# A change to a kernel

A Trainium2 kernel in raw Bass. Each change is traced through the code before it is run; then its result is given, and at the end why.

## The reference

~~~python
import numpy as np
import jax
import jax.numpy as jnp
def _softmax(x, axis=-1):
    return jax.nn.softmax(x, axis=axis)
def _gelu(x):
    return jax.nn.gelu(x, approximate=True)
def _silu(x):
    return jax.nn.silu(x)
def _sigmoid(x):
    return jax.nn.sigmoid(x)
def _layernorm(x, axis=-1, eps=1e-5):
    m = jnp.mean(x, axis=axis, keepdims=True)
    v = jnp.var(x, axis=axis, keepdims=True)
    return (x - m) / jnp.sqrt(v + eps)
def _scatter_add(tgt, idx, src, axis=0):
    return tgt.at[idx].add(src)
def _segment_sum(src, seg, n):
    return jax.ops.segment_sum(src, seg, n)
kernel_name = 'mk_adj_resnorm_d1_adj_256_fcae62'
def setup_inputs(seed: int = 0):
    np.random.seed(seed)
    _w = jnp.asarray
    def _rec_inputs():
        import jax
        import jax.numpy as jnp
        _gk = jax.random.key(seed)
        x = -0.0002928 + 1 * jax.random.normal(jax.random.fold_in(_gk, 1), (8, 2048, 256), jnp.float32)
        _a = jax.random.bernoulli(jax.random.fold_in(_gk, 2), 0.015625, (8, 2048, 2048))
        _a = jnp.logical_or(_a, jnp.swapaxes(_a, -1, -2))
        _a = jnp.logical_or(_a, jnp.eye(2048, dtype=bool))
        adj = _a.astype(jnp.int32)
        return x, adj
    x, adj = _rec_inputs()
    def _L0_gnn_setup():
        import jax, jax.numpy as jnp
        import numpy as np
        ALPHA = 0.2
        NEG_INF = -9000000000000000.0
        key = jax.random.key(seed)
        k1, k2, k3, k4 = jax.random.split(key, 4)
        B, N, D = (8, 2048, 256)
        h = jax.random.normal(k1, (B, N, D), dtype=jnp.float32)
        adj = jax.random.randint(k2, (B, N, N), 0, 2, dtype=jnp.int32)
        W = jax.random.normal(k3, (D, D), dtype=jnp.float32) * (1.0 / np.sqrt(D))
        a = jax.random.normal(k4, (2 * D, 1), dtype=jnp.float32) * 0.05
        return {'h': h, 'adj': adj, 'W': W, 'a': a}
    _L0_gnn_all = _L0_gnn_setup()
    _L0_gnn_in = {k: v for k, v in _L0_gnn_all.items() if k in ('W', 'a', )}
    del _L0_gnn_all
    return {
        "x": x,
        "adj": adj,
        "L0_gnn_W": _L0_gnn_in["W"],
        "L0_gnn_a": _L0_gnn_in["a"],
    }
def reference(x, adj, L0_gnn_W, L0_gnn_a):
    import jax
    import jax.numpy as jnp
    def _L0_gnn_ref(h, adj, W, a):
        import jax, jax.numpy as jnp
        import numpy as np
        ALPHA = 0.2
        NEG_INF = -9000000000000000.0
        Wh = jnp.einsum('bnd,od->bno', h, W)
        D = Wh.shape[-1]
        a1, a2 = (a[:D, 0], a[D:, 0])
        s1 = Wh @ a1
        s2 = Wh @ a2
        e = jax.nn.leaky_relu(s1[:, :, None] + s2[:, None, :], negative_slope=ALPHA)
        e = jnp.where(adj > 0, e, NEG_INF)
        attention = jax.nn.softmax(e, axis=-1)
        h_prime = jnp.einsum('bij,bjd->bid', attention, Wh)
        return h_prime
    x = _layernorm(x + _L0_gnn_ref(x, adj, L0_gnn_W, L0_gnn_a), axis=-1)
    return x
_drawn_inputs = setup_inputs
def setup_inputs(seed=0):
    import zlib
    import numpy as np
    out = dict(_drawn_inputs(seed))
    spreads = {}
    factors = {}
    for name, (base, spread) in spreads.items():
        noise = np.random.default_rng([zlib.crc32(name.encode()), seed]).standard_normal(out[name].shape)
        drawn = base * np.exp(spread * noise) if base else spread * noise
        out[name] = jnp.asarray(drawn.astype(out[name].dtype))
    for name, factor in factors.items():
        out[name] = (out[name] * factor).astype(out[name].dtype)
    return out
~~~

## The kernel

This version passes the check below. Parts that the changes do not touch are left out, as marked.

~~~python
import math
from contextlib import ExitStack
import concourse.bass as bass
from concourse import mybir
P = 128
ALPHA = 0.2
NEG_INF = -9.0e15
LN_EPS = 1e-5
SCORE_BOUND = 6.0
VAR_MIN, VAR_MAX = 1e-3, 256.0
XW_SCALE = 64.0
WH_SCALE = XW_SCALE * XW_SCALE
D_SCALE = 16.0
LOG_D = math.log(D_SCALE / WH_SCALE)
Q_SCALE = 64.0
LOG_Q = math.log(Q_SCALE)
Q_MIN = Q_SCALE * math.exp(-(1 - ALPHA) * SCORE_BOUND)
Q_MAX = Q_SCALE * math.exp((1 - ALPHA) * SCORE_BOUND)
ROUND_DOWN = 1 - 2.0 ** -11
ALU = mybir.AluOpType
ACT = mybir.ActivationFunctionType
F32 = mybir.dt.float32
# ... lines 23 to 27 left out
AX_X = mybir.AxisListType.X
QE, CE, DE = range(3)
NX = 3
S2, S1 = range(2)
class Count:
    def __init__(self):
        self.base, self.n = 0, 0
    def round(self, base):
        self.base, self.n = base, 0
    def add(self, k=1):
        self.n += k
        return self.base + self.n
def gat_kernel(nc, x, adj, W, a, out):
    B, N, D = x.shape
    KB = D // P
    NT = N // P
    R = 4
    GR = R * P
    GN = N // GR
    TQ = 4
    QC = TQ * P
    NM = NX + D
    D1 = D - 1
    PM = NX + D1
    NG = NM + 2
    STEPS = B * NT
    GROUPS = B * GN
    XS = 3
# ... lines 56 to 58 left out
    outf = out.rearrange("b n d -> (b n) d")
    s1_dram = nc.dram_tensor("s1_rows", [GROUPS, GR], F32, kind="Internal").ap()
    with ExitStack() as ctx:
        def sb(name, shape, dt=F32):
            return ctx.enter_context(nc.sbuf_tensor(name, shape, dt))
        def psum(name, shape, dt=F32):
            return ctx.enter_context(nc.psum_tensor(name, shape, dt))
        def sem(name):
            return ctx.enter_context(nc.semaphore(name))
# ... lines 68 to 79 left out
        xT = sb("xT", [P, 2, 2, KB, P], F16)
        yb = sb("yb", [P, 2, R, D])
        dj = sb("dj", [P, 2])
        qc = sb("qc", [P, STEPS, 2])
        words = sb("words", [P, STEPS, 2])
        down = sb("down", [P, 4, 2])
        rd = sb("rd", [P, 2])
        sums = sb("sums", [P, 2, R])
        nmu = sb("nmu", [P, 2, R])
        ssq = sb("ssq", [P, 2, R])
        ve = sb("ve", [P, 2, R])
        rs = sb("rs", [P, 2])
        nb = sb("nb", [P, 2])
        sq = sb("sq", [P, D])
        upper = sb("upper", [P, D])
        z = sb("z", [P, D])
        tot = sb("tot", [P, 2])
        code = sb("code", [P, 2, 2 * P], I32)
        bits = sb("bits", [P, 4], I32)
        consts = sb("consts", [P, 6])
        ok = sb("ok", [P, 2, R])
        all_ok = sb("all_ok", [P, 4])
        in_range = sb("in_range", [P, 2, STEPS, 2])
        verdict = sb("verdict", [P, 1], I32)
        ones = sb("ones", [P, P])
        zeros = sb("zeros", [P, R, 1])
        g_st = sb("g_st", [P, 16])
        spare = sb("spare", [P, 5])
        ps_c = psum("ps_c", [P, 512])
        ps_e = psum("ps_e", [P, 512])
        acc = [psum(f"acc{i}", [P, 512]) for i in range(2)]
        ps_x = [psum(f"ps_x{i}", [P, 512]) for i in range(2)]
        ps_w = [psum(f"ps_w{i}", [P, 512]) for i in range(2)]
        w_in = sem("w_in")
        ident_zero = sem("ident_zero")
        ident_ok = sem("ident_ok")
        wt_ps = sem("wt_ps")
        wt_ok = sem("wt_ok")
# ... lines 118 to 124 left out
        s1_in = [sem(f"s1_in{i}") for i in range(2)]
        stored = [sem(f"stored{i}") for i in range(2)]
        mask_ok = sem("mask_ok")
        folded = sem("folded")
# ... lines 129 to 138 left out
        ext_ok = sem("ext_ok")
        dj_ok = sem("dj_ok")
        hi_ok = sem("hi_ok")
        lo_ok = sem("lo_ok")
        acc_ps = sem("acc_ps")
        words_ok = sem("words_ok")
        y_ok = sem("y_ok")
        up_ok = sem("up_ok")
        z_ok = sem("z_ok")
        last_ok = sem("last_ok")
        wp_ok = sem("wp_ok")
        mean_ok = sem("mean_ok")
        sq_ok = sem("sq_ok")
        rs_ok = sem("rs_ok")
        o_ok = sem("o_ok")
        ok_all = sem("ok_all")
        ok_all_chain = sem("ok_all_chain")
        ok_ps = sem("ok_ps")
        verdict_ok = sem("verdict_ok")
        g_x_in = sem("g_x_in")
        g_xT_ps = sem("g_xT_ps")
        g_xT_ok = sem("g_xT_ok")
        g_wh_ps = sem("g_wh_ps")
        g_wh_ok = sem("g_wh_ok")
        g_s2_out = sem("g_s2_out")
        g_s2_in = sem("g_s2_in")
        g_adj_in = sem("g_adj_in")
        g_xr_in = sem("g_xr_in")
        g_mask_ok = sem("g_mask_ok")
        g_e_ok = sem("g_e_ok")
        g_p_ok = sem("g_p_ok")
        g_pT_ps = sem("g_pT_ps")
# ... lines 171 to 178 left out
        dve_chain = sem("dve_chain")
        pool_chain = sem("pool_chain")
        hi_chain = sem("hi_chain")
        U0, A0 = 2, 1
        wp = yb[:, 1].rearrange("p r d -> p (r d)")[:, 0:KB * PM].rearrange("p (k o) -> p k o", k=KB)
        g_x = xg[:, 0, 0]
        g_xT = s1r[:, 0, 0:KB * P].rearrange("p (k n) -> p k n", k=KB)
# ... lines 186 to 194 left out
        LOW, HIGH = 0, 1
# ... lines 196 to 200 left out
        HI, LO = 0, 1
# ... lines 202 to 214 left out
        def row_home(r):
            return r // R % 2, r % R, r % 2
        def x_home(X):
            if X == XS:
                return xr[:, 1], x_first, 16
            slot, turn = (X, 1) if X < XS else ((X - 1) % XS, (X - 1) // XS + 1)
            return xg[:, slot], x_in[slot], turn * 16
        def wait(eng, s, value):
            if not isinstance(value, int) or value > 0:
                eng.wait_ge(s, value)
        def run(group):
            for g in range(GROUPS):
                group(g // GN, g % GN // 2, g % 2, g // GN % 2)
        @block.sync
        def _(sp):
# ... lines 230 to 232 left out
            def known(*values):
                for value in values:
                    if not isinstance(value, int):
                        sp.compute_val(value)
            def x_rows(X):
                return xf[bass.ds(X * GR, GR), :].rearrange("(c p) d -> p c d", p=P)
            def load_quad(X, c, masks):
                src = adjf[bass.ds(X * GR, GR), c * QC:(c + 1) * QC].rearrange("(p r) j -> p r j", r=R)
                known(src.offset * 4, masks)
                wait(sp, mask_ok, masks)
                sp.dma_start(adj_q[:, c], src).then_inc(adj_in[c], 16)
            def load_x(X):
                home, signal, _ = x_home(X)
                if X > XS:
                    sp.wait_ge(xT_ps, (X - (3 if X > 6 else 4)) * 4 + 4)
                sp.dma_start(home, x_rows(X)).then_inc(signal, 16)
            for X in range(4):
# ... lines 250 to 255 left out
            def group(b, gp, gpar, par):
                G = b * GN + gp * 2 + gpar
                if G + 6 < GROUPS:
                    load_x(G + 6)
                if -1 <= G < GROUPS - 2:
                    src = s1_dram[bass.ds(G + 2, 1), :].broadcast_to([P, GR])
                    wait(sp, s1_out[gpar], 32 * b + 16 * gp + 32)
                    wait(sp, w_ok, G * 4 + 4)
                    sp.dma_start(s1r[:, gpar], src).then_inc(s1_in[gpar], 16)
                for c in range(4):
                    X, slot = (G + 2, 3) if c == 0 else (G + 3, c - 1)
                    if X < GROUPS:
                        load_quad(X, slot, G * 4 + c + 8)
                    if c == 1 and G < GROUPS - 1:
                        wait(sp, mean_ok, G * 4)
                        if G < 1:
                            sp.wait_ge(xT_ps, G * 4 + 16)
                        sp.dma_start(xr[:, (gpar + 1) % 2], x_rows(G + 1)).then_inc(xr_in[(gpar + 1) % 2], 16)
            group(-1, 1, 1, 1)
            run(group)
            def general():
                with sp.Fori(0, B) as b:
                    with sp.Fori(0, NT) as t:
                        k = b * NT + t
                        rows = xf[bass.ds(k * P, P), :]
                        known(k + 1, rows.offset * 4)
                        sp.wait_ge(g_xT_ps, k + 1)
                        sp.dma_start(g_x, rows).then_inc(g_x_in, 16)
                    row = g_s2_dram[bass.ds(b, 1), :]
                    known((b + 1) * NT + 1, row.offset * 4)
                    sp.wait_ge(g_wh_ok, (b + 1) * NT + 1)
                    with nc.allow_non_contiguous_dma("one word of a partition and tile"):
                        sp.dma_start(row.rearrange("o (t p) -> p (o t)", p=P), g_wh[:, :, NM + S2]).then_inc(g_s2_out, 16)
                    known((b + 1) * 16)
                    sp.wait_ge(g_s2_out, (b + 1) * 16)
                    sp.dma_start(g_s2, row.broadcast_to([P, N])).then_inc(g_s2_in, 16)
                    with sp.Fori(0, NT) as t:
                        k = b * NT + t
                        rows, arows, orows = xf[bass.ds(k * P, P), :], adjf[bass.ds(k * P, P), :], outf[bass.ds(k * P, P), :]
                        known(k + 1, rows.offset * 4, arows.offset * 4, orows.offset * 4)
                        sp.wait_ge(g_mask_ok, k + 1)
                        sp.dma_start(g_adj, arows).then_inc(g_adj_in, 16)
                        sp.wait_ge(g_res_ok, k + 1)
                        sp.dma_start(g_xr, rows).then_inc(g_xr_in, 16)
                        sp.wait_ge(g_y_ok, k + 1)
                        sp.dma_start(orows, g_out).then_inc(g_stored, 16)
                sp.wait_ge(g_stored, B * NT * 16 + 16)
            sp.wait_ge(verdict_ok, 1)
            with sp.If(sp.value_load(verdict[0:1, 0:1], min_val=0, max_val=1) != 0):
                general()
        @block.gpsimd
        def _(pool):
            nc.gpsimd.memset(ident[:], 0.0).then_inc(ident_zero, 1)
            pool.wait_ge(ident_zero, 1)
            nc.gpsimd.affine_select(out=ident[:], in_=ident[:], compare_op=ALU.not_equal, fill=1.0, base=0,
                                    pattern=[[-1, P]], channel_multiplier=1).then_inc(ident_ok, 1)
            pool.wait_ge(consts_ok, 14)
            K = 3
            def four_words(X):
                wait(pool, ext_ok, X * 4 + 4)
                four = qc[:, bass.ds(X * 4, 4), :]
                nc.gpsimd.tensor_tensor(word_half[:, bass.ds(X * 4, 4), :, HIGH], four,
                                        down[:], ALU.mult).then_inc(hi_chain, 1)
                wait(pool, hi_chain, X + 1)
                nc.gpsimd.tensor_tensor(word_half[:, bass.ds(X * 4, 4), :, LOW], four,
                                        word_half[:, bass.ds(X * 4, 4), :, HIGH],
                                        ALU.subtract).then_inc(words_ok, 1)
            def group(b, gp, gpar, par):
                for c in range(4):
                    at = At(b, gp, gpar, c, par)
                    if c == 2 and at.proj:
                        four_words(at.G + 4)
                    slot, row, i = row_home(at.s)
                    s = at.s
                    if c == 0:
                        wait(pool, xr_in[slot], 32 * b + 16 * gp + 16)
                        wait(pool, stored[slot], 32 * b + 16 * gp + 16)
                        nc.gpsimd.tensor_tensor(yb[:, slot, :, D1:D], xr[:, slot, :, D1:D], zeros[:], ALU.add).then_inc(last_ok, 1)
                    wait(pool, y_ok, s + 1 + U0)
                    nc.gpsimd.tensor_tensor(tot[:, i:i + 1], sums[:, slot, row:row + 1], xr[:, slot, row, D1:D],
                                            ALU.add).then_inc(pool_chain, 1)
                    wait(pool, last_ok, at.G + 1)
                    wait(pool, pool_chain, s * K + 1)
                    nc.gpsimd.tensor_tensor(nmu[:, slot, row:row + 1], tot[:, i:i + 1], consts[:, 2:3],
                                            ALU.mult).then_inc(mean_ok, 1)
                    wait(pool, sq_ok, s + 1)
                    nc.gpsimd.tensor_scalar(ve[:, slot, row:row + 1], ssq[:, slot, row:row + 1], 1.0 / D, LN_EPS,
                                            ALU.mult, ALU.add).then_inc(pool_chain, 1)
                    wait(pool, o_ok, s - 1)
                    wait(pool, pool_chain, s * K + 2)
                    nc.gpsimd.tensor_tensor(rs[:, i:i + 1], ve[:, slot, row:row + 1], consts[:, 1:2], ALU.pow).then_inc(pool_chain, 1)
                    wait(pool, mean_ok, s + 1)
                    wait(pool, pool_chain, s * K + 3)
                    nc.gpsimd.tensor_tensor(nb[:, i:i + 1], nmu[:, slot, row:row + 1], rs[:, i:i + 1],
                                            ALU.mult).then_inc(rs_ok, 1)
            for X in range(GN):
                four_words(X)
            run(group)
        @block.tensor
        def _(pe):
            pe.wait_ge(ident_ok, 1)
            pe.wait_ge(w_in, 32)
            for kb in range(KB):
                for ob in range(KB):
                    mm = pe.transpose(acc[0][:, kb * D + ob * P:kb * D + (ob + 1) * P],
                                      w_sb[:, ob, kb * P:(kb + 1) * P], ident[:])
            mm.then_inc(acc_ps, A0)
            for kb in range(KB):
# ... lines 364 to 367 left out
            PARTS = ((0, 0), (1, 0), (0, 1))
            def x_tile(n):
                home, signal, value = x_home(n // R)
                if n % R == 0:
                    pe.wait_ge(signal, value)
                for kb in range(KB):
                    mm = pe.transpose(ps_x[n % 2][:, kb * P:(kb + 1) * P], home[:, n % R, kb * P:(kb + 1) * P], ident[:])
                mm.then_inc(xT_ps, 1)
            def project(i):
                for kb in range(KB):
                    for xp, wp in PARTS:
                        mm = pe.matmul(ps_w[i][:, 0:PM], xT[:, i, xp, kb, :], wt_hl[:, wp, kb, :],
                                       start=(kb == 0 and xp + wp == 0), stop=(kb == KB - 1 and wp == 1))
                mm.then_inc(wh_ps, 1)
# ... lines 382 to 395 left out
            def first_batch():
                x_tile(0)
                x_tile(1)
                pe.wait_ge(wt_lo_ok, 1)
                for n in range(NT):
                    pe.wait_ge(xT_ok, n + 1)
                    if n + 2 <= NT:
                        x_tile(n + 2)
                    wait(pe, lo_ok, n - 1)
                    project(n % 2)
                    if n == 5:
                        pe.wait_ge(words_ok, 1)
                        for i in range(TQ):
                            mm = pe.transpose(acc[0][:, i * P:(i + 1) * P], words[:, i, 0:1].broadcast_to([P, P]), ident[:])
                        mm.then_inc(row_ps, 1)
                        code_pair(0, 0, 0)
                    if n == 10:
                        code_pair(1, 1, 2)
            first_batch()
            def group(b, gp, gpar, par):
                for c in range(4):
                    at = At(b, gp, gpar, c, par)
                    s, G, n, m = at.s, at.G, at.s + 16, at.s + 4
                    if at.split and c % 2 == 0 and s > 0:
                        code_pair(G * 2 + 2 + c // 2, c // 2, m)
                    if at.xpose or at.proj:
                        pe.wait_ge(xT_ok, n + 1)
                    if at.xpose:
                        x_tile(n + 1)
                    if at.proj:
                        pe.wait_ge(lo_ok, n - 1)
                        project(c % 2)
                    wait(pe, z_ok, s - 1)
                    for q in range(4):
                        if s == 0 and q == 3:
                            code_pair(2, 0, 4)
                        if c == 0:
                            pe.wait_ge(w_ok, G * 4 + q + 1)
                            pe.wait_ge(lo_ok, b * NT + q * TQ + TQ)
                        mm = aggregate(c, gpar, par, range(q * TQ, q * TQ + TQ))
                    mm.then_inc(acc_ps, 1)
            run(group)
            pe.wait_ge(ok_all, 1)
            pe.matmul(ps_w[0][:, 0:1], ones[:], all_ok[:, 2:3], start=True, stop=True).then_inc(ok_ps, 1)
            def general():
                with pe.Fori(0, B) as b:
                    with pe.Fori(0, NT) as t:
                        k = b * NT + t
                        pe.wait_ge(g_x_in, (k + 1) * 16)
                        for kb in range(KB):
                            mm = pe.transpose(ps_x[0][:, kb * P:(kb + 1) * P], g_x[:, kb * P:(kb + 1) * P], ident[:])
                        mm.then_inc(g_xT_ps, 1)
                        pe.wait_ge(g_xT_ok, k + 1)
                        pe.wait_ge(g_wh_ok, k + 1)
                        for kb in range(KB):
                            mm = pe.matmul(ps_w[0][:, 0:NG], g_xT[:, kb, :], wt[:, kb, :],
                                           start=(kb == 0), stop=(kb == KB - 1))
                        mm.then_inc(g_wh_ps, 1)
                    with pe.Fori(0, NT) as t:
                        k = b * NT + t
                        pe.wait_ge(g_p_ok, k + 1)
                        for j in range(NT):
                            mm = pe.transpose(g_ps_t[j // TQ][:, j % TQ * P:(j % TQ + 1) * P],
                                              g_e[:, j * P:(j + 1) * P], ident[:])
                        mm.then_inc(g_pT_ps, 1)
                        pe.wait_ge(g_pT_ok, k + 1)
                        pe.wait_ge(g_res_ok, k + 1)
                        for j in range(NT):
                            mm = pe.matmul(ps_x[0][:, 0:D], g_pT[:, j, :], g_wh[:, j, NX:NM],
                                           start=(j == 0), stop=(j == NT - 1))
                        mm.then_inc(g_o_ps, 1)
# ... lines 467 to 470 left out
        def _(act):
            act.wait_ge(consts_ok, 14)
            nc.scalar.activation(spare[:, 0:1], consts[:, 0:1], ACT.Exp)
            act.wait_ge(wt_ps, 1)
            nc.scalar.activation(wt[:, :, NX:NM], acc[0][:, 0:KB * D].rearrange("p (k o) -> p k o", k=KB), ACT.Copy)
            sc12 = acc[1][:, 0:2 * KB].rearrange("p (k o) -> p k o", k=KB)
# ... lines 477 to 479 left out
            def x_high(n):
                act.wait_ge(xT_ps, n + 1)
                wait(act, wh_ps, n - 1)
                nc.scalar.activation(xT[:, n % 2, 0], ps_x[n % 2][:, 0:KB * P].rearrange("p (k o) -> p k o", k=KB),
                                     ACT.Copy, scale=XW_SCALE).then_inc(xT_hi_ok, 1)
            def values(n):
                i, bank = n % 2, ps_w[n % 2]
                act.wait_ge(wh_ps, n + 1)
                wait(act, lo_ok, n - 1)
                nc.scalar.activation(dj[:, i:i + 1], bank[:, DE:DE + 1], ACT.Exp,
                                     scale=1 / WH_SCALE, bias=consts[:, 3:4]).then_inc(dj_ok, 1)
                nc.scalar.activation(qc[:, n], bank[:, QE:CE + 1],
                                     ACT.Exp, scale=1 / WH_SCALE, bias=consts[:, 4:5]).then_inc(ext_ok, 1)
                act.wait_ge(dj_ok, n + 1)
                nc.scalar.activation(v[:, n // NT % 2, n % NT, HI], bank[:, NX:NX + D], ACT.Identity,
                                     scale=dj[:, i:i + 1]).then_inc(hi_ok, 1)
            def store_row(X):
                act.wait_ge(words_ok, X + 1)
                with nc.allow_non_contiguous_dma("512 words"):
                    act.dma_start(s1_dram[bass.ds(X, 1), :].rearrange("o (c p) -> p (o c)", p=P),
                                  words[:, bass.ds(X * 4, 4), 0]).then_inc(s1_out[X % 2], 16)
            def mask_quad(q):
                slot = q % TQ
                act.wait_ge(adj_in[slot], (q // TQ + 1) * 16)
                wait(act, code_ok, (q - TQ) // 2 + 1)
                act.wait_ge(mask_ok, q)
                nc.scalar.activation(
                    bytes_of[:, slot * QC * R:(slot + 1) * QC * R].rearrange("p (j r) -> p r j", r=R),
                    adj_q[:, slot], ACT.Sign, bias=consts[:, 5:6]).then_inc(mask_ok, 1)
            x_high(0)
            act.wait_ge(wt_ok, 1)
            act.wait_ge(wp_ok, 1)
            nc.scalar.activation(wt_hl[:, 0], wp, ACT.Copy, scale=XW_SCALE).then_inc(wt_hi_ok, 1)
            x_high(1)
            def upper_half(r):
                act.wait_ge(acc_ps, r + 1 + A0)
                wait(act, z_ok, r)
                nc.scalar.activation(upper[:], acc[r % 2][:, D:2 * D], ACT.Copy).then_inc(up_ok, 1)
            def squares(r):
                slot, row, i = row_home(r)
                act.wait_ge(mean_ok, r + 1)
                wait(act, sq_ok, r)
                nc.scalar.activation(sq[:], yb[:, slot, row], ACT.Square, bias=nmu[:, slot, row:row + 1],
                                     accum_out=ssq[:, slot, row:row + 1]).then_inc(sq_ok, 1)
            def normalise(r):
                slot, row, i = row_home(r)
                act.wait_ge(rs_ok, r + 1)
                nc.scalar.activation(yb[:, slot, row], yb[:, slot, row], ACT.Identity,
                                     bias=nb[:, i:i + 1], scale=rs[:, i:i + 1]).then_inc(o_ok, 1)
                if row == 3:
                    act.wait_ge(o_ok, r + 1)
                    act.dma_start(outf[bass.ds(r // R * GR, GR), :].rearrange("(c p) d -> p c d", p=P),
                                  yb[:, slot]).then_inc(stored[slot], 16)
            def first_batch():
                for n in range(NT):
                    if n + 2 <= NT:
                        x_high(n + 2)
                    values(n)
                    if n == 5:
                        act.wait_ge(row_ps, 1)
                        nc.scalar.activation(s1r[:, 0], acc[0][:], ACT.Copy).then_inc(s1_in[0], 16)
                    if n in (8, 12):
                        store_row(n // 4 - 1)
                    if n in (5, 8, 12, 14, 15):
                        mask_quad((5, 8, 12, 14, 15).index(n) + 2)
            first_batch()
            def group(b, gp, gpar, par):
                for c in range(4):
                    at = At(b, gp, gpar, c, par)
                    s, n = at.s, at.s + 16
                    if s > 0:
                        upper_half(s - 1)
                    if at.xpose:
                        x_high(n + 1)
                    if c == 1 and at.s1_out:
                        wait(act, s1_in[1 - gpar], 32 * b + 16 * gp + 16 * ((gpar + 1) // 2) + 16)
                        store_row(at.G + 3)
                    if at.proj:
                        values(n)
                    if at.mask:
                        mask_quad(s + 7)
                    if s > 1:
                        normalise(s - 2)
                    if s > 0:
                        squares(s - 1)
            run(group)
            upper_half(STEPS - 1)
            normalise(STEPS - 2)
            squares(STEPS - 1)
            normalise(STEPS - 1)
            for i in range(2):
                act.wait_ge(stored[i], GROUPS // 2 * 16 + 16)
            def general():
                with act.Fori(0, B * NT) as k:
                    act.wait_ge(g_e_ok, k + 1)
                    nc.scalar.activation(g_e, g_e, ACT.Exp, bias=g_st[:, 1:2],
                                         accum_out=g_st[:, 2:3]).then_inc(g_p_ok, 1)
                    act.wait_ge(g_var_ok, k + 1)
                    nc.scalar.activation(g_st[:, 12:13], g_st[:, 11:12], ACT.Sqrt).then_inc(g_std_ok, 1)
            act.wait_ge(verdict_ok, 1)
            with act.If(act.value_load(verdict[0:1, 0:1], min_val=0, max_val=1) != 0):
                general()
        @block.vector
        def _(dve):
            nc.vector.memset(consts[:, 0:1], LN_EPS).then_inc(consts_ok, 1)
            nc.vector.memset(consts[:, 1:2], -0.5).then_inc(consts_ok, 1)
            nc.vector.memset(consts[:, 2:3], -1.0 / D).then_inc(consts_ok, 1)
            nc.vector.memset(consts[:, 3:4], LOG_D).then_inc(consts_ok, 1)
            nc.vector.memset(consts[:, 4:5], LOG_Q).then_inc(consts_ok, 1)
            nc.vector.memset(down[:], ROUND_DOWN).then_inc(consts_ok, 1)
            nc.vector.memset(zeros[:], 0.0).then_inc(consts_ok, 1)
            nc.vector.memset(consts[:, 5:6], -0.5).then_inc(consts_ok, 1)
            nc.vector.memset(bits[:, 0:1].bitcast(U8), 1).then_inc(consts_ok, 1)
            for k in range(1, 4):
                nc.vector.memset(bits[:, k:k + 1], k).then_inc(consts_ok, 1)
            for i in range(2):
                nc.vector.memset(ps_w[i][:, PM:PM + 1], WH_SCALE).then_inc(consts_ok, 1)
            nc.vector.memset(ok[:], 1.0).then_inc(stored[0], 16)
            nc.vector.memset(spare[:, 1:2], 0.0).then_inc(stored[1], 16)
            nc.vector.memset(spare[:, 2:3], 0.0).then_inc(y_ok, U0)
            nc.vector.memset(spare[:, 4:5], 0.0).then_inc(s1_out[0], 16)
            chain = Count()
            def link(ins):
                ins.then_inc(dve_chain, 1)
                return chain.add()
            def x_low(n):
                dve.wait_ge(xT_hi_ok, n + 1)
                nc.vector.scalar_tensor_tensor(out=xT[:, n % 2, 1],
                                               in0=ps_x[n % 2][:, 0:KB * P].rearrange("p (k o) -> p k o", k=KB),
                                               scalar=XW_SCALE, in1=xT[:, n % 2, 0],
                                               op0=ALU.mult, op1=ALU.subtract).then_inc(xT_ok, 1)
            def value_low(n):
                i, vt = n % 2, v[:, n // NT % 2, n % NT]
                dve.wait_ge(hi_ok, n + 1)
                nc.vector.scalar_tensor_tensor(out=vt[:, LO], in0=ps_w[i][:, NX:NX + D],
                                               scalar=dj[:, i:i + 1], in1=vt[:, HI],
                                               op0=ALU.mult, op1=ALU.subtract).then_inc(lo_ok, 1)
            dve.wait_ge(wt_ok, 1)
            nc.vector.tensor_scalar(wp[:, :, 0:NX], wt[:, :, 0:NX], 1.0, None, ALU.mult)
# ... lines 619 to 623 left out
            nc.vector.scalar_tensor_tensor(out=wt_hl[:, 1], in0=wp, scalar=XW_SCALE, in1=wt_hl[:, 0],
                                           op0=ALU.mult, op1=ALU.subtract).then_inc(wt_lo_ok, 1)
            x_low(1)
            class Finish:
                def __init__(self, at, back=1):
                    last = at.c - back
                    self.on = at.after_first
                    self.slot, self.c = (at.gpar, last) if last >= 0 else (1 - at.gpar, 3)
                    self.at, self.k, self.i = at, at.s - back + 1, self.c % 2
                def halves(self):
                    dve.wait_ge(up_ok, self.k)
                    nc.vector.tensor_tensor(z[:], acc[self.i][:, 0:D], upper[:], ALU.add).then_inc(z_ok, 1)
                def divisor(self):
                    dve.wait_ge(z_ok, self.k)
                    self.rd = link(nc.vector.reciprocal(rd[:, self.i:self.i + 1], z[:, D1:D]))
                def residual(self):
                    i, at = self.i, self.at
                    if self.c == 0:
                        wait(dve, xr_in[self.slot], 32 * at.b + 16 * at.gp + 16)
                        wait(dve, stored[self.slot], 32 * at.b + 16 * at.gp + 16)
                    wait(dve, dve_chain, self.rd)
                    nc.vector.scalar_tensor_tensor(out=yb[:, self.slot, self.c, 0:D1], in0=z[:, 0:D1],
                                                   scalar=rd[:, i:i + 1], in1=xr[:, self.slot, self.c, 0:D1],
                                                   op0=ALU.mult, op1=ALU.add,
                                                   accum_out=sums[:, self.slot, self.c:self.c + 1]).then_inc(y_ok, 1)
            def check(r):
                slot, row, i = row_home(r)
                if row < 3:
                    return
                dve.wait_ge(rs_ok, r + 1)
                nc.vector.scalar_tensor_tensor(out=ok[:, 0], in0=ve[:, slot], scalar=VAR_MIN, in1=ok[:, 0],
                                               op0=ALU.is_gt, op1=ALU.mult)
                nc.vector.scalar_tensor_tensor(out=ok[:, 1], in0=ve[:, slot], scalar=VAR_MAX, in1=ok[:, 1],
                                               op0=ALU.is_lt, op1=ALU.mult)
            def first_mask(slot):
                dve.wait_ge(adj_in[slot], 16)
                nc.vector.tensor_scalar(
                    bytes_of[:, slot * QC * R:(slot + 1) * QC * R].rearrange("p (j r) -> p r j", r=R),
                    adj_q[:, slot], 0, 1.0, ALU.is_gt, ALU.mult).then_inc(mask_ok, 1)
            def fold(pair, half):
                wait(dve, mask_ok, pair * 2 + 2)
                nc.vector.scalar_tensor_tensor(out=quarters[:, half, 0::2], in0=quarters[:, half, 1::2],
                                               scalar=bits[:, 1:2], in1=quarters[:, half, 0::2],
                                               op0=ALU.logical_shift_left, op1=ALU.bitwise_or).then_inc(folded, 1)
            def pack(pair, half):
                wait(dve, folded, pair + 1)
                wait(dve, codeT_ps, pair - 1)
                nc.vector.scalar_tensor_tensor(out=code[:, half], in0=quarters[:, half, 2],
                                               scalar=bits[:, 2:3], in1=quarters[:, half, 0],
                                               op0=ALU.logical_shift_left, op1=ALU.bitwise_or).then_inc(code_ok, 1)
            def unpack(c, pair, m):
                wait(dve, codeT_ps, pair + 1)
                wait(dve, w_ok, m)
                for i in range(2):
                    k = c % 2 * 2 + i
                    if k == 0:
                        last = nc.vector.tensor_scalar(edge_words[:, i], codeT[:, c // 2], bits[:, 0:1], None,
                                                       ALU.bitwise_and)
                    else:
                        last = nc.vector.tensor_scalar(edge_words[:, i], codeT[:, c // 2], bits[:, k:k + 1], bits[:, 0:1],
                                                       ALU.logical_shift_right, ALU.bitwise_and)
                last.then_inc(edges_ok, 1)
            def weights(c, m, slot, first):
                wait(dve, edges_ok, m + 1)
                wait(dve, words_ok, first + c + 1)
                for j in range(TQ):
                    last = nc.vector.scalar_tensor_tensor(out=w[:, slot, c * TQ + j], in0=s1r[:, slot],
                                                          scalar=words[:, (first + c) * TQ + j, 1:2],
                                                          in1=edge_bytes[:, j * GR:(j + 1) * GR],
                                                          op0=ALU.max, op1=ALU.mult)
                last.then_inc(w_ok, 1)
            def first_quad(q):
                unpack(q, q // 2, q)
                dve.wait_ge(s1_in[0], 16)
                weights(q, q, 0, 0)
            def first_batch():
                for n in range(NT):
                    if n + 2 <= NT:
                        x_low(n + 2)
                    value_low(n)
                    if n == 2:
                        first_mask(0)
                    if n == 4:
                        first_mask(1)
                        fold(0, 0)
                        pack(0, 0)
                    if n == 9:
                        fold(1, 1)
                        pack(1, 1)
                    if n == 15:
                        fold(2, 0)
                        pack(2, 0)
                    if n in (5, 8, 12, 15):
                        first_quad((5, 8, 12, 15).index(n))
            first_batch()
            def group(b, gp, gpar, par):
                for c in range(4):
                    at = At(b, gp, gpar, c, par)
                    s, n, m = at.s, at.s + 16, at.s + 4
                    rows = Finish(at)
                    pair = at.G * 2 + (c + 5) // 2
                    if at.fold:
                        fold(pair, pair % 2)
                    if rows.on:
                        rows.halves()
                    if at.xpose:
                        x_low(n + 1)
                    if rows.on:
                        rows.divisor()
                    if at.fold:
                        pack(pair, pair % 2)
                    if rows.on:
                        rows.residual()
                    if at.split:
                        unpack(c, at.G * 2 + 2 + c // 2, m)
                    if s > 2:
                        check(s - 3)
                    if at.split:
                        if c == 0:
                            wait(dve, s1_in[1 - gpar], 32 * b + 16 * gp + 16 * ((gpar + 1) // 2) + 16)
                        weights(c, m, 1 - gpar, (at.G + 1) // GN * GN)
                    if at.proj:
                        value_low(n)
            run(group)
            rows = Finish(At(B - 1, 1, 1, 3, 1), back=0)
            rows.halves()
            rows.divisor()
            rows.residual()
            check(STEPS - 1)
            flat = [in_range[:, i].rearrange("p s c -> p (s c)") for i in range(2)]
            nc.vector.memset(ones[:], 1.0).then_inc(ok_all_chain, 1)
            nc.vector.tensor_scalar(in_range[:, 0], qc[:], Q_MAX, None, ALU.is_lt).then_inc(ok_all_chain, 1)
            dve.wait_ge(ok_all_chain, 2)
            nc.vector.scalar_tensor_tensor(out=in_range[:, 1], in0=qc[:], scalar=Q_MIN, in1=in_range[:, 0],
                                           op0=ALU.is_gt, op1=ALU.mult).then_inc(ok_all_chain, 1)
            dve.wait_ge(ok_all_chain, 3)
            nc.vector.tensor_reduce(all_ok[:, 0:1], flat[1], AX_X, ALU.min).then_inc(ok_all_chain, 1)
            nc.vector.tensor_reduce(all_ok[:, 1:2], ok[:].rearrange("p k r -> p (k r)"), AX_X, ALU.min)\
              .then_inc(ok_all_chain, 1)
            dve.wait_ge(ok_all_chain, 5)
            nc.vector.tensor_tensor(all_ok[:, 2:3], all_ok[:, 0:1], all_ok[:, 1:2], ALU.mult).then_inc(ok_all, 1)
            dve.wait_ge(ok_ps, 1)
            nc.vector.tensor_scalar(verdict[:], ps_w[0][:, 0:1], P - 0.5, None, ALU.is_lt).then_inc(verdict_ok, 1)
            def general():
                CH = 11
                for i in range(2):
                    dve.wait_ge(stored[i], GROUPS // 2 * 16 + 16)
                for i, free in enumerate((g_xT_ps, g_wh_ok, g_mask_ok, g_res_ok)):
                    nc.vector.memset(g_st[:, i:i + 1], 0.0).then_inc(free, 1)
                nc.vector.memset(g_st[:, 4:5], 0.0).then_inc(g_stored, 16)
                with dve.Fori(0, B) as b:
                    with dve.Fori(0, NT) as t:
                        k = b * NT + t
                        dve.wait_ge(g_xT_ps, k + 2)
                        nc.vector.tensor_copy(g_xT, ps_x[0][:, 0:KB * P].rearrange("p (k o) -> p k o", k=KB))\
                          .then_inc(g_xT_ok, 1)
                        dve.wait_ge(g_wh_ps, k + 1)
                        nc.vector.tensor_copy(g_wh[:, bass.ds(t, 1), :].rearrange("p o d -> p (o d)"), ps_w[0][:, 0:NG])\
                          .then_inc(g_wh_ok, 1)
                    with dve.Fori(0, NT) as t:
                        k = b * NT + t
                        n = [0]
                        def link(ins):
                            n[0] += 1
                            ins.then_inc(g_chain, 1)
                            dve.wait_ge(g_chain, k * CH + n[0])
                        s1 = g_wh[:, bass.ds(t, 1), NM + S1:NM + S1 + 1].rearrange("p o d -> p (o d)")
                        dve.wait_ge(g_adj_in, (k + 1) * 16)
                        dve.wait_ge(g_s2_in, (b + 1) * 16)
                        nc.vector.tensor_scalar(g_m, g_adj, 0, None, ALU.is_gt).then_inc(g_mask_ok, 1)
                        link(nc.vector.tensor_scalar(g_e, g_s2, s1, None, ALU.add))
                        link(nc.vector.scalar_tensor_tensor(out=g_e, in0=g_e, scalar=ALPHA, in1=g_e,
                                                            op0=ALU.mult, op1=ALU.max))
                        dve.wait_ge(g_mask_ok, k + 2)
                        link(nc.vector.tensor_tensor(g_e, g_e, g_m, ALU.mult))
                        link(nc.vector.tensor_scalar(g_m, g_m, -1.0, -NEG_INF, ALU.add, ALU.mult))
                        link(nc.vector.tensor_tensor(g_e, g_e, g_m, ALU.add))
                        link(nc.vector.tensor_reduce(g_st[:, 0:1], g_e, AX_X, ALU.max))
                        nc.vector.tensor_scalar(g_st[:, 1:2], g_st[:, 0:1], -1.0, None, ALU.mult).then_inc(g_e_ok, 1)
                        dve.wait_ge(g_pT_ps, k + 1)
                        for j in range(NT // TQ):
                            cp = nc.vector.tensor_copy(g_pT[:, j * TQ:(j + 1) * TQ].rearrange("p t q -> p (t q)"),
                                                       g_ps_t[j][:])
                        cp.then_inc(g_pT_ok, 1)
                        dve.wait_ge(g_p_ok, k + 1)
                        link(nc.vector.reciprocal(g_st[:, 3:4], g_st[:, 2:3]))
                        dve.wait_ge(g_o_ps, k + 1)
                        dve.wait_ge(g_xr_in, (k + 1) * 16)
                        nc.vector.scalar_tensor_tensor(out=g_y, in0=ps_x[0][:, 0:D], scalar=g_st[:, 3:4], in1=g_xr,
                                                       op0=ALU.mult, op1=ALU.add, accum_out=g_st[:, 4:5])\
                          .then_inc(g_res_ok, 1)
                        dve.wait_ge(g_res_ok, k + 2)
                        link(nc.vector.tensor_scalar(g_st[:, 10:11], g_st[:, 4:5], 1.0 / D, None, ALU.mult))
                        link(nc.vector.tensor_scalar(g_y, g_y, g_st[:, 10:11], None, ALU.subtract))
                        link(nc.vector.scalar_tensor_tensor(out=g_sq, in0=g_y, scalar=1.0 / D, in1=g_y,
                                                            op0=ALU.mult, op1=ALU.mult, accum_out=g_st[:, 5:6]))
                        nc.vector.tensor_scalar(g_st[:, 11:12], g_st[:, 5:6], LN_EPS, None, ALU.add).then_inc(g_var_ok, 1)
                        dve.wait_ge(g_std_ok, k + 1)
                        link(nc.vector.reciprocal(g_st[:, 13:14], g_st[:, 12:13]))
                        dve.wait_ge(g_stored, k * 16 + 16)
                        nc.vector.tensor_scalar(g_out, g_y, g_st[:, 13:14], None, ALU.mult).then_inc(g_y_ok, 1)
                        assert n[0] == CH, n
            dve.wait_ge(verdict_ok, 1)
            with dve.If(dve.value_load(verdict[0:1, 0:1], min_val=0, max_val=1) != 0):
                general()
_INS = ["x", "adj", "L0_gnn_W", "L0_gnn_a"]
def kernel(**inputs):
# ... lines 831 to 836 left out
    for name in _INS:
        arr = _np.ascontiguousarray(inputs[name])
        arrays[f"in_{name}"] = arr
        args.append(nc.dram_tensor(f"in_{name}", arr.shape, _mybir.dt.from_np(arr.dtype), kind="ExternalInput").ap())
    y = nc.dram_tensor("out_y", arrays["in_x"].shape, F32, kind="ExternalOutput").ap()
# ... lines 842 to 845 left out
~~~

## The check

Each version is built for the chip and then run in the instruction-level simulator with its race detector on. The run must end, and the outputs must be finite and agree with the reference within bounds. A version can fail by a data race, a semaphore race, a deadlock, NaN or inf, wrong values, a read of memory that it has not written, or a refusal by the build. The simulator fills memory that was never written with NaN and refuses most reads of bytes that still belong to an earlier tile.

## Change 1, to the kernel above

~~~diff
--- before.py
+++ after.py
@@ -102,6 +102,8 @@
         in_range = sb("in_range", [P, 2, STEPS, 2])
         verdict = sb("verdict", [P, 1], I32)
         ones = sb("ones", [P, P])
+        st = sb("st", [P, 6])
+        mv = sb("mv", [P, 2])
         zeros = sb("zeros", [P, R, 1])
         g_st = sb("g_st", [P, 16])
         spare = sb("spare", [P, 5])
@@ -148,6 +150,9 @@
         last_ok = sem("last_ok")
         wp_ok = sem("wp_ok")
         mean_ok = sem("mean_ok")
+        var_ok = sem("var_ok")
+        last_st = sem("last_st")
+        last_mv = sem("last_mv")
         sq_ok = sem("sq_ok")
         rs_ok = sem("rs_ok")
         o_ok = sem("o_ok")
@@ -155,6 +160,7 @@
         ok_all_chain = sem("ok_all_chain")
         ok_ps = sem("ok_ps")
         verdict_ok = sem("verdict_ok")
+        checked = sem("checked")
         g_x_in = sem("g_x_in")
         g_xT_ps = sem("g_xT_ps")
         g_xT_ok = sem("g_xT_ok")
@@ -310,7 +316,7 @@
             nc.gpsimd.affine_select(out=ident[:], in_=ident[:], compare_op=ALU.not_equal, fill=1.0, base=0,
                                     pattern=[[-1, P]], channel_multiplier=1).then_inc(ident_ok, 1)
             pool.wait_ge(consts_ok, 14)
-            K = 3
+            K = 2
             def four_words(X):
                 wait(pool, ext_ok, X * 4 + 4)
                 four = qc[:, bass.ds(X * 4, 4), :]
@@ -331,6 +337,9 @@
                         wait(pool, xr_in[slot], 32 * b + 16 * gp + 16)
                         wait(pool, stored[slot], 32 * b + 16 * gp + 16)
                         nc.gpsimd.tensor_tensor(yb[:, slot, :, D1:D], xr[:, slot, :, D1:D], zeros[:], ALU.add).then_inc(last_ok, 1)
+                    if s == STEPS - 1:
+                        last_row(slot, row, i)
+                        return
                     wait(pool, y_ok, s + 1 + U0)
                     nc.gpsimd.tensor_tensor(tot[:, i:i + 1], sums[:, slot, row:row + 1], xr[:, slot, row, D1:D],
                                             ALU.add).then_inc(pool_chain, 1)
@@ -340,14 +349,27 @@
                                             ALU.mult).then_inc(mean_ok, 1)
                     wait(pool, sq_ok, s + 1)
                     nc.gpsimd.tensor_scalar(ve[:, slot, row:row + 1], ssq[:, slot, row:row + 1], 1.0 / D, LN_EPS,
-                                            ALU.mult, ALU.add).then_inc(pool_chain, 1)
+                                            ALU.mult, ALU.add).then_inc(var_ok, 1)
                     wait(pool, o_ok, s - 1)
-                    wait(pool, pool_chain, s * K + 2)
+                    wait(pool, var_ok, s + 1)
                     nc.gpsimd.tensor_tensor(rs[:, i:i + 1], ve[:, slot, row:row + 1], consts[:, 1:2], ALU.pow).then_inc(pool_chain, 1)
                     wait(pool, mean_ok, s + 1)
-                    wait(pool, pool_chain, s * K + 3)
+                    wait(pool, pool_chain, s * K + 2)
                     nc.gpsimd.tensor_tensor(nb[:, i:i + 1], nmu[:, slot, row:row + 1], rs[:, i:i + 1],
                                             ALU.mult).then_inc(rs_ok, 1)
+            def last_row(slot, row, i):
+                pool.wait_ge(last_mv, 1)
+                nc.gpsimd.tensor_scalar(ve[:, slot, row:row + 1], mv[:, 1:2], 1.0, LN_EPS,
+                                        ALU.mult, ALU.add).then_inc(var_ok, 1)
+                pool.wait_ge(o_ok, STEPS - 2)
+                nc.gpsimd.tensor_scalar(nmu[:, slot, row:row + 1], mv[:, 0:1], -1.0, 0.0,
+                                        ALU.mult, ALU.add).then_inc(mean_ok, 1)
+                pool.wait_ge(var_ok, STEPS)
+                nc.gpsimd.tensor_tensor(rs[:, i:i + 1], ve[:, slot, row:row + 1], consts[:, 1:2], ALU.pow).then_inc(pool_chain, 1)
+                pool.wait_ge(mean_ok, STEPS)
+                pool.wait_ge(pool_chain, (STEPS - 1) * K + 1)
+                nc.gpsimd.tensor_tensor(nb[:, i:i + 1], nmu[:, slot, row:row + 1], rs[:, i:i + 1],
+                                        ALU.mult).then_inc(rs_ok, 1)
             for X in range(GN):
                 four_words(X)
             run(group)
@@ -521,6 +543,10 @@
                 wait(act, sq_ok, r)
                 nc.scalar.activation(sq[:], yb[:, slot, row], ACT.Square, bias=nmu[:, slot, row:row + 1],
                                      accum_out=ssq[:, slot, row:row + 1]).then_inc(sq_ok, 1)
+            def store_rows(r, lo, hi):
+                slot = r // R % 2
+                act.dma_start(outf[bass.ds((r + lo) * P, (hi - lo) * P), :].rearrange("(c p) d -> p c d", p=P),
+                              yb[:, slot, lo:hi]).then_inc(stored[slot], 16)
             def normalise(r):
                 slot, row, i = row_home(r)
                 act.wait_ge(rs_ok, r + 1)
@@ -528,8 +554,10 @@
                                      bias=nb[:, i:i + 1], scale=rs[:, i:i + 1]).then_inc(o_ok, 1)
                 if row == 3:
                     act.wait_ge(o_ok, r + 1)
-                    act.dma_start(outf[bass.ds(r // R * GR, GR), :].rearrange("(c p) d -> p c d", p=P),
-                                  yb[:, slot]).then_inc(stored[slot], 16)
+                    if r == STEPS - 1:
+                        store_rows(r - 3, 3, R)
+                    else:
+                        store_rows(r - 3, 0, R)
             def first_batch():
                 for n in range(NT):
                     if n + 2 <= NT:
@@ -565,10 +593,11 @@
             run(group)
             upper_half(STEPS - 1)
             normalise(STEPS - 2)
-            squares(STEPS - 1)
+            act.wait_ge(o_ok, STEPS - 1)
+            store_rows(STEPS - R, 0, R - 1)
             normalise(STEPS - 1)
-            for i in range(2):
-                act.wait_ge(stored[i], GROUPS // 2 * 16 + 16)
+            act.wait_ge(stored[0], GROUPS // 2 * 16 + 16)
+            act.wait_ge(stored[1], GROUPS // 2 * 16 + 32)
             def general():
                 with act.Fori(0, B * NT) as k:
                     act.wait_ge(g_e_ok, k + 1)
@@ -650,11 +679,11 @@
                 slot, row, i = row_home(r)
                 if row < 3:
                     return
-                dve.wait_ge(rs_ok, r + 1)
+                dve.wait_ge(var_ok, r + 1)
                 nc.vector.scalar_tensor_tensor(out=ok[:, 0], in0=ve[:, slot], scalar=VAR_MIN, in1=ok[:, 0],
-                                               op0=ALU.is_gt, op1=ALU.mult)
+                                               op0=ALU.is_gt, op1=ALU.mult).then_inc(checked, 1)
                 nc.vector.scalar_tensor_tensor(out=ok[:, 1], in0=ve[:, slot], scalar=VAR_MAX, in1=ok[:, 1],
-                                               op0=ALU.is_lt, op1=ALU.mult)
+                                               op0=ALU.is_lt, op1=ALU.mult).then_inc(checked, 1)
             def first_mask(slot):
                 dve.wait_ge(adj_in[slot], 16)
                 nc.vector.tensor_scalar(
@@ -716,11 +745,22 @@
                     if n in (5, 8, 12, 15):
                         first_quad((5, 8, 12, 15).index(n))
             first_batch()
+            def scores():
+                flat = [in_range[:, i].rearrange("p s c -> p (s c)") for i in range(2)]
+                nc.vector.memset(ones[:], 1.0).then_inc(ok_all_chain, 1)
+                nc.vector.tensor_scalar(in_range[:, 0], qc[:], Q_MAX, None, ALU.is_lt).then_inc(ok_all_chain, 1)
+                dve.wait_ge(ok_all_chain, 2)
+                nc.vector.scalar_tensor_tensor(out=in_range[:, 1], in0=qc[:], scalar=Q_MIN, in1=in_range[:, 0],
+                                               op0=ALU.is_gt, op1=ALU.mult).then_inc(ok_all_chain, 1)
+                dve.wait_ge(ok_all_chain, 3)
+                nc.vector.tensor_reduce(all_ok[:, 0:1], flat[1], AX_X, ALU.min).then_inc(ok_all_chain, 1)
             def group(b, gp, gpar, par):
                 for c in range(4):
                     at = At(b, gp, gpar, c, par)
                     s, n, m = at.s, at.s + 16, at.s + 4
                     rows = Finish(at)
+                    if s == STEPS - 2:
+                        scores()
                     pair = at.G * 2 + (c + 5) // 2
                     if at.fold:
                         fold(pair, pair % 2)
@@ -749,15 +789,13 @@
             rows.halves()
             rows.divisor()
             rows.residual()
+            dve.wait_ge(y_ok, STEPS + U0)
+            dve.wait_ge(last_ok, GROUPS)
+            nc.vector.bn_stats(st[:], yb[:, rows.slot, rows.c]).then_inc(last_st, 1)
+            dve.wait_ge(last_st, 1)
+            nc.vector.bn_aggr(mv[:], st[:]).then_inc(last_mv, 1)
             check(STEPS - 1)
-            flat = [in_range[:, i].rearrange("p s c -> p (s c)") for i in range(2)]
-            nc.vector.memset(ones[:], 1.0).then_inc(ok_all_chain, 1)
-            nc.vector.tensor_scalar(in_range[:, 0], qc[:], Q_MAX, None, ALU.is_lt).then_inc(ok_all_chain, 1)
-            dve.wait_ge(ok_all_chain, 2)
-            nc.vector.scalar_tensor_tensor(out=in_range[:, 1], in0=qc[:], scalar=Q_MIN, in1=in_range[:, 0],
-                                           op0=ALU.is_gt, op1=ALU.mult).then_inc(ok_all_chain, 1)
-            dve.wait_ge(ok_all_chain, 3)
-            nc.vector.tensor_reduce(all_ok[:, 0:1], flat[1], AX_X, ALU.min).then_inc(ok_all_chain, 1)
+            dve.wait_ge(checked, 2 * GROUPS)
             nc.vector.tensor_reduce(all_ok[:, 1:2], ok[:].rearrange("p k r -> p (k r)"), AX_X, ALU.min)\
               .then_inc(ok_all_chain, 1)
             dve.wait_ge(ok_all_chain, 5)
@@ -767,7 +805,7 @@
             def general():
                 CH = 11
                 for i in range(2):
-                    dve.wait_ge(stored[i], GROUPS // 2 * 16 + 16)
+                    dve.wait_ge(stored[i], GROUPS // 2 * 16 + 16 + 16 * i)
                 for i, free in enumerate((g_xT_ps, g_wh_ok, g_mask_ok, g_res_ok)):
                     nc.vector.memset(g_st[:, i:i + 1], 0.0).then_inc(free, 1)
                 nc.vector.memset(g_st[:, 4:5], 0.0).then_inc(g_stored, 16)
~~~

### Trace

1. Hunks in order:
- New SBUF `st` [P,6] and `mv` [P,2].
- New semaphores `var_ok`, `last_st`, `last_mv`, `checked`.
- Pool `K` 3→2; row 127 goes to `last_row`; the `ve` write increments `var_ok`.
- New `last_row` writes `ve`, `nmu`, `rs`, `nb` from `mv`.
- ACT gets `store_rows`; the last group is stored as rows 0..2 and then row 3; `squares(STEPS - 1)` goes; the final `stored[1]` wait rises.
- `check` waits on `var_ok` and increments `checked` twice.
- `scores()` is taken from the tail and runs at s == 126.
- The tail gains `bn_stats`, `bn_aggr` and a `checked` wait.
- The `stored` waits in `general` change.

2. Sizes: N=2048, NT=16, GN=4, STEPS=128, GROUPS=32. `run` unrolls in Python over 32 groups; the last has G=31, slot 1. `__init__` of the `At` helper is left out; its fields are taken from their uses.

3. Pool chain. An ordinary row now increments `pool_chain` at `tot` and at `rs`. Row 0: `tot` makes 1 and the wait is 0*2+1; `rs` makes 2 and the wait is 2. Row 60: waits 121 and 122. Row 126: waits 253 and 254. Row 127 skips `tot`, so `rs` makes 255, and `(STEPS - 1) * K + 1` = 255. `var_ok` reaches s+1 at each `ve`, and 128 from `last_row`, which is what `pool.wait_ge(var_ok, STEPS)` asks. The Trainium skill's GPSIMD page warns that consecutive Pool instructions are no barrier between cores, but each dependent pair here has its wait: `ve`→`rs` by `var_ok`, `nmu` by `mean_ok` 128, `rs`→`nb` by `pool_chain` 255.

4. Does the early `return` skip anything needed? Row 127 has c=3. The c==0 copy that raises `last_ok` ran at s=124, and c==2 `four_words` precedes it, so only the ordinary row body is skipped. The `y_ok` wait that went with it is replaced by `last_mv`, which follows the DVE's own `y_ok` wait.

5. WAR in `last_row`: `rs[:, 1]` and `nb[:, 1]` were last read by `normalise(125)`, whose increment makes `o_ok` 126; `pool.wait_ge(o_ok, STEPS - 2)` is 126. `nmu[:, 1, 3]` was last read for row 119, which finished before group 29's store; the `stored[1]` ≥ 256 wait at s=124 covers it. `ve[:, 1]` was last read on DVE by `check(119)`, far ahead of the `bn_aggr` whose completion the pool waits on.

6. Who writes what `bn_stats` reads? `yb[:, 1, 3, 0:D1]` comes from `residual`; `y_ok` totals 2+128 = 130, and the wait is STEPS+U0 = 130. Column 255 comes from the pool copy; `last_ok` totals 32, and the wait is GROUPS. `Finish(At(B - 1, 1, 1, 3, 1), back=0)` gives last=3, hence slot 1 and c=3. ACT meanwhile normalises other rows only. `normalise(127)` writes this row after `rs_ok` 128, which lies after `last_mv`. `st` is awaited through `last_st` before `bn_aggr`.

7. Are the statistics the same quantity? The old mean is (`sums` over 255 columns + `xr` column 255) / 256, and the pool copy puts exactly that last value in `yb`. So the 256-wide mean agrees. Old `ve` is sum of squares / D + eps; the new one is var*1.0 + LN_EPS, with `mv` column 1 the population variance. `nmu` is minus the mean. 256 elements of fp32 into six statistics and then two is the usual shape of this pair, though the Trainium skill does not give its operand rules. All operands are fp32 in SBUF.

8. `check` now leaves earlier. For r=3, at DVE s=6, it waits `var_ok` 4, set by the `ve` it reads; rows 0..2 were awaited by the pool before. Did the lost `rs_ok` wait protect later DVE writes? `sums` and `yb` of a slot are rewritten only after `wait(dve, stored[self.slot], ...)`, and that store needs the slot's `rs_ok`. `ve` for group G+2 needs `y_ok` from residuals queued well after the check, and VectorE is strict FIFO. No protection is lost.

9. `checked`: rows 3,7,...,123 are checked in the loop (31) and 127 in the tail, twice each: 64 = 2*GROUPS. Before the reduce over `ok`, that wait is complete. Between `check(123)` and `check(127)` lie step 127 and the tail, so the read-modify-write of `ok` is not adjacent; `last_st` and others are also waited on between.

10. Is `qc` complete at s=126? `proj` ends with n=127, about s=111. `weights` for batch 7 waits `words_ok` first+c+1 = 28+3+1 = 32 by s=123, and `four_words(31)` waits `ext_ok` 128 first. All `qc` columns are therefore written and ordered before `scores()`. Its chain makes 1,2 (wait 2), 3 (wait 3), 4; the tail reduce makes 5 (wait 5). `ones` is complete by then, before `ok_all` frees the PE. Any alias of `ones` or `in_range` in the omitted views is unseen.

11. Store: `normalise(126)` makes `o_ok` 127, awaited before `store_rows(124, 0, 3)`. It takes DRAM rows 15872..16255 from `yb[:, 1, 0:3]`; the last store takes 16256..16383 from row 3. The activation on row 3 is disjoint from the in-flight read. For other groups (r-3)*128 equals r//4*512, and the slot is the same.

12. Two DMAs in flight share `stored[1]`, which the DMA page warns about. Totals: `stored[0]` 16+16*16 = 272; `stored[1]` 16+15*16+32 = 288. The only waits after both are issued ask 288, the full total, so no partial count can satisfy them. The earlier wait of 256 precedes the data both stores need. `general` asks 272 and 288.

13. Removed `squares(127)`: `sq_ok` ends at 127; the highest wait is row 126's, 127. `mean_ok` consumers on SP stop at 120. Deadlock at the tail? DVE `residual`→`bn_stats`→`bn_aggr`, pool `ve`→...→`rs_ok` 128, ACT `normalise(127)`; `o_ok` 126 comes from ACT at step 127, needing nothing of row 127. No cycle.

14. Weighing: all counts close, and each new read has a writer ordered before it. The riskiest new access is `bn_stats` reading a row made by two engines, closed by `dve.wait_ge(y_ok, STEPS + U0)` and `dve.wait_ge(last_ok, GROUPS)`. Remaining doubt lies in unseen aliases and builder details. The forecast is a pass.

Verdict before the run: it passes the check (chance of passing: 89 in 100).

### Result

The version passed the check. It also gave the right result on a Trainium2 chip.

## Why change 1 passed

A near version failed with a data race:

~~~text
RaceCondition: Single-core race (core 0)
READ(ok) without proper synchronization with prior op WRITE(ok) which is DVE instruction #1629, but this READ is only synchronized with DVE instructions through #1628.
Prior Instruction I-14631 : DVE TensorScalarPtr wait:S[var_ok]>=128 out=[dt.float32@ok_set:[[8, 128], [1, 4]]] in=[dt.float32@ve_set+4:[[8, 128], [1, 4]], 0.001, dt.float32@ok_set:[[8, 128], [1, 4]]] op0=AluOpType.is_gt reverse0=False op1=AluOpType.mult reverse1=False apply_transpose=False is_tensor_scalar_addr=False is_scalar_tensor_tensor=True is_tensor_tensor_scan=False negate_second_output=False 
[cut]
~~~

From that version to this one:

~~~diff
--- before.py
+++ after.py
@@ -161,4 +161,5 @@
         ok_ps = sem("ok_ps")
         verdict_ok = sem("verdict_ok")
+        checked = sem("checked")
         g_x_in = sem("g_x_in")
         g_xT_ps = sem("g_xT_ps")
@@ -681,7 +682,7 @@
                 dve.wait_ge(var_ok, r + 1)
                 nc.vector.scalar_tensor_tensor(out=ok[:, 0], in0=ve[:, slot], scalar=VAR_MIN, in1=ok[:, 0],
-                                               op0=ALU.is_gt, op1=ALU.mult)
+                                               op0=ALU.is_gt, op1=ALU.mult).then_inc(checked, 1)
                 nc.vector.scalar_tensor_tensor(out=ok[:, 1], in0=ve[:, slot], scalar=VAR_MAX, in1=ok[:, 1],
-                                               op0=ALU.is_lt, op1=ALU.mult)
+                                               op0=ALU.is_lt, op1=ALU.mult).then_inc(checked, 1)
             def first_mask(slot):
                 dve.wait_ge(adj_in[slot], 16)
@@ -795,4 +796,5 @@
             nc.vector.bn_aggr(mv[:], st[:]).then_inc(last_mv, 1)
             check(STEPS - 1)
+            dve.wait_ge(checked, 2 * GROUPS)
             nc.vector.tensor_reduce(all_ok[:, 1:2], ok[:].rearrange("p k r -> p (k r)"), AX_X, ALU.min)\
               .then_inc(ok_all_chain, 1)
~~~

The change could most easily have broken at the tail reduction of `ok`. In the kernel before it, `check(STEPS - 1)` was followed on the same queue by the score instructions and `dve.wait_ge(ok_all_chain, 2)` and `3`. Those waits cover instructions queued after the check, and they protected the reduce. Moving that block into `scores()` at `s == STEPS - 2` leaves the reduce directly behind the check.

The near version shows the gap. Its message names the write with `wait:S[var_ok]>=128`, the `is_gt` of the last check (DVE #1629), and an `ok` read synchronised only through #1628. The read is likely `tensor_reduce(all_ok[:, 1:2], ...)`. #1628 is likely `bn_aggr`, which reaches DVE through `last_mv`, the pool's `ve` write and `var_ok`.

Here both check instructions increment `checked`, and `dve.wait_ge(checked, 2 * GROUPS)` asks for 64. That is 32 checked rows times two, so it cannot pass before the last `is_lt` completes.

The rule comes from the message and from the Trainium skill's VectorE page: program order, even with the DRAIN, does not make a same-engine read after write safe. That page also says one intervening op removed staleness in its measurements, so the named `is_gt` write may be harmless on a chip. The `is_lt` write sits next to the reduce. The near version on a chip: not run.

The trace in hindsight. The forecast was right. Step 9 decided it: 31 rows in the loop plus row 127, twice each, make 64, and the wait stands before the reduce over `ok`. It does not say which waits had protected that read before the score block moved, and step 14 ranks the `bn_stats` read as riskiest instead, though the near run failed at `ok`.

Recounted: `pool_chain` 253, 254, 255; `y_ok` 130; `stored` 272 and 288; `sq_ok` 127.

Steps 2 and 10 lean on the left-out `At`, and step 7 on the usual shape of the `bn_stats` pair. The result settles that the build accepts the pair, that the values hold, and that unseen aliases caused no failure in the simulator run.

To carry over. When a block with semaphore waits is moved away from between a write and a read on VectorE, check what still waits for the completion of that write, and count the new semaphore through its last writer.
